# A change to a kernel

A Trainium2 kernel in raw Bass. Each change is traced through the code before it is run; then its result is given, and at the end why.

## The inputs

The reference program's inputs, by name, type and shape:

~~~text
x: float32 [4, 1024, 256]
ctx_1024: float32 [4, 154, 256]
mask_1x1xSxS2_bk0: bool [1, 1, 1024, 154]
L0_xattn_Wq: float32 [256, 256]
L0_xattn_Wk: float32 [256, 256]
L0_xattn_Wv: float32 [256, 256]
L0_xattn_Wo: float32 [256, 256]
L0_xattn_bo: float32 [256]
L0_ffn_weight: float32 [256, 256]
L0_ffn_bias: float32 [256]
~~~

## The kernel

This version passes the check below. Parts that the changes do not touch are left out, as marked.

~~~python
from contextlib import ExitStack
import concourse.bass as bass
from concourse import mybir
ALU = mybir.AluOpType
ACT = mybir.ActivationFunctionType
X = mybir.AxisListType.X
XY = mybir.AxisListType.XY
F32 = mybir.dt.float32
F16 = mybir.dt.float16
BF16 = mybir.dt.bfloat16
F8 = mybir.dt.float8e4
I32 = mybir.dt.int32
U8 = mybir.dt.uint8
RMAX = bass.bass_isa.ReduceOp.max
P = 128
H = 16
DK = 16
NP = H // 2
G = H // 4
T = 4
R = P * T
LW = 32
KR = 97 + H
KM = 97
NEG = -60000.0
EPS = 1e-5
RS = 64.0
SB = 2
MB = 3
ZX = 10
ZX_0 = 7
ZC = 14
LAG = 3
NU = T * NP
EARLY = 26
WITH = (2, 2, 3, 2, 1, 2, 1, 3, 1, 2, 3, 2, 5, 2, 1, 0, 0, 0, 0, 0)
WITH_0 = (0, 1, 2, 2, 2, 2, 1, 3, 1, 5, 3, 2, 2, 3, 2, 1, 0, 0, 0, 0)
MZ = 15
CH = 5
NC = G * CH
def units(with_z, z, part=0, parts=1):
    lo, n = sum(with_z[:z]), with_z[z]
    return range(lo + n * part // parts, lo + n * (part + 1) // parts)
def at(k, per, plus=0):
    return k[0] * (2 * per) + (k[1] * per + plus)
def ahead(k, d):
    n = k[1] + d
    return (k[0] + n // 2, n % 2)
def first(k, d=0):
    return isinstance(k[0], int) and 2 * k[0] + k[1] - d < 0
def xattn_ffn(nc, x, ctx, mask, wq, wk, wv, wo, bo, wf, bf, out):
    B, S, D = x.shape
    SK = ctx.shape[1]
    C = D // P
    L = SK - P
    KP = P + LW
    CT = SK // 2
    NB = B * S // R
    VB = H * LW + G * P
    ST = S // R
    assert D == C * P and D == H * DK and 0 < L <= LW and ST == 2 and CT * 2 == SK and NB == 2 * B
    x_rows = x.rearrange("b (s p t) c -> (b s) p t c", p=P, t=T)
    out_rows = out.rearrange("b (s p t) c -> (b s) p t c", p=P, t=T)
    mask_rows = mask.rearrange("a h (s p t) k -> p s t (a h k)", p=P, t=T)
    q_dram = nc.dram_tensor("q_dram", (2, 2, D, R), F16, kind="Internal").ap()
    k_dram = nc.dram_tensor("k_dram", (2, D, B * KP), F16, kind="Internal").ap()
    s_dram = nc.dram_tensor("s_dram", (H * R,), F32, kind="Internal").ap()
    r_dram = nc.dram_tensor("r_dram", (2, H * R), F16, kind="Internal").ap()
    with ExitStack() as stack:
        def sb(name, shape, dt):
            return stack.enter_context(nc.sbuf_tensor(name, shape, dt))
        def sem(name):
            return stack.enter_context(nc.semaphore(name))
# ... lines 74 to 88 left out
        v_now = sb("v_now", [P, VB], F32)
        mask_in = sb("mask_in", [P, ST * T, SK], U8)
        row_keep = sb("row_keep", [P, ST * T], F32)
        col_part = sb("col_part", [P, SK], F32)
# ... lines 93 to 112 left out
        o_t = sb("o_t", [P, 2, G, R], F32)
# ... lines 114 to 122 left out
        x1 = sb("x1", [P, T, D], F32)
# ... lines 124 to 126 left out
        rs_c = sb("rs_c", [P, 2, T], F32)
        xq = sb("xq", [P, T, D], F8)
        xq_t = sb("xq_t", [P, C, R], BF16)
        x1_bf = sb("x1_bf", [P, T, D], F32)
        ff = sb("ff", [P, T, D], F16)
        y = sb("y", [P, 2, T, D], F32)
        raw = p_t[:].rearrange("p a c r -> p (a c r)")
        NW = C * D
        w_raw = raw[:, 0:4 * NW].rearrange("p (i o n) -> p i o n", i=4, o=C)
# ... lines 136 to 140 left out
        ctx_in = y[0:CT].rearrange("p a t c -> p (a t) c")
# ... lines 142 to 144 left out
        ctx_t = spare[:, 0:C * B * SK].rearrange("p (c k) -> p c k", c=C)
        keep = spare[:, C * B * SK:C * B * SK + ST * T * SK].rearrange("p (t k) -> p t k", k=SK)
        ps = stack.enter_context(nc.psum_tensor("ps", [P, 8, 512], F32))
        SC, OB, MX, GP = 0, SB, SB + 1, SB + 1 + MB
# ... lines 149 to 152 left out
        ctx_in_s = sem("ctx_in_s")
        w_in = [sem(f"w_in{i}") for i in range(5)]
# ... lines 155 to 208 left out
        pv_done = sem("pv_done")
        ot_out = sem("ot_out")
        a_in = [sem("a_in0"), sem("a_in1")]
        sums_sent = sem("sums_sent")
# ... lines 213 to 224 left out
        lnc_pool = sem("lnc_pool")
        xq_ready = sem("xq_ready")
        xqt_done = sem("xqt_done")
        xqt_out = sem("xqt_out")
        x1bf_ready = sem("x1bf_ready")
        ff_done = sem("ff_done")
        ff_out = sem("ff_out")
        y_ready = sem("y_ready")
# ... lines 233 to 236 left out
            sem(f"past_{e}") for e in ("sp", "pool", "act", "dve", "pe"))
        LAST = (B - 1, 1)
        block = stack.enter_context(nc.Block())
        @block.sync
        def _(sp):
            def load_x_a(k):
                if not first(k, 2):
                    sp.wait_ge(xn_ready, at(k, 1, -1))
                sp.sem_inc(past_sp, 1)
                sp.dma_start(x_a[:, k[1]], x_rows[bass.ds(at(k, 1), 1)].rearrange("s p t c -> p (s t) c")
                             ).then_inc(x_a_in[k[1]], 16)
            def send_q(k):
                sp.wait_ge(qhi_out, at(k, C, C))
                sp.wait_ge(qlo_out, at(k, C, C))
                for n, part in enumerate((q_hi, q_lo)):
                    sp.dma_start(q_dram[k[1], n].rearrange("(c p) r -> p c r", p=P), part[:]).then_inc(q_sent, 16)
            def stack_q(k, half):
                sp.wait_ge(q_sent, at(k, 32, 32))
                if not first(k, 2):
                    sp.sem_inc(past_sp, 1)
                    sp.wait_ge(sc_done, at(k, NC, (half - 3) * NC // 2))
                for n, part in enumerate((0, 0, 1)):
                    sp.dma_start(q_st[32 * n:32 * n + 32, k[1], 4 * half:4 * half + 4],
                                 q_dram[k[1], part].rearrange("(p d) r -> d p r", d=32)[:, 4 * half:4 * half + 4]
                                 ).then_inc(q_stacked[k[1]][half], 16)
            def stack_m(k):
                sp.wait_ge(mt_out, at(k, 1, 1))
                sp.dma_start(q_st[KM:KR, k[1]], m_t[:, None, :].to_broadcast([H, NP, R])).then_inc(m_stacked[k[1]], 16)
            def outputs(k, g):
                sp.wait_ge(ot_out, at(k, G, g + 1))
                if g == 0 and not first(k, 2):
                    sp.sem_inc(past_sp, 1)
                    sp.wait_ge(at_ready, at(k, C, -C))
                sp.dma_start(a_raw[64 * (g % 2):64 * (g % 2) + 64, k[1], g // 2], o_t[0:P:2, k[1], g]
                             ).then_inc(a_in[k[1]], 16)
            def gather_sums(k):
                sp.wait_ge(ot_out, at(k, G, G))
                sp.dma_start(s_dram.rearrange("(g i r) -> i g r", i=4, r=R), o_t[1:P:32, k[1]]
                             ).then_inc(sums_sent, 16)
                sp.wait_ge(sums_sent, at(k, 16, 16))
                if not first(k, 1):
                    sp.sem_inc(past_sp, 1)
                    sp.wait_ge(recip, at(k, 1))
                sp.dma_start(sums[:, :], s_dram.rearrange("(p w) -> p w", p=P)).then_inc(sums_in, 16)
            def send_reciprocals(k):
                sp.wait_ge(rs_split, at(k, 2, 2))
                sp.dma_start(r_dram.rearrange("i (p w) -> p i w", p=P), rs_16[:]).then_inc(rs_sent, 16)
                sp.wait_ge(rs_sent, at(k, 16, 16))
                if not first(k, 1):
                    sp.sem_inc(past_sp, 1)
                    sp.wait_ge(rs_spread, at(k, C))
                sp.dma_start(rs_row[:, :], r_dram.rearrange("i (h r) -> (i h) r", r=R)).then_inc(rsrow_in, 16)
            def keys_of(b):
                return k_all[:].rearrange("r p s b k -> r (p s) (b k)")[:, :, bass.ds(b * KP, KP)]
            def half_of(keys, half):
                return keys[:, NP * half:NP * half + NP]
            def k_max_for(b, half):
                sp.dma_start(half_of(k_max[:].rearrange("r p s k -> r (p s) k"), half), half_of(keys_of(b), half)
                             ).then_inc(kmax_in[half], 16)
            def k_now_for(b, half):
                sp.dma_start(half_of(k_now[:].rearrange("r p s k -> r (p s) k"), half), half_of(keys_of(b), half)
                             ).then_inc(know_in[half], 16)
            def v_now_for(b, half):
                W = VB // 4
                sp.dma_start(v_now[:].rearrange("p (m n) -> p m n", m=2)[:, :, W * half:W * half + W],
                             v_all[:].rearrange("p b (m n) -> p (b m) n", m=2)[:, bass.ds(b * 2, 2),
                                                                              W * half:W * half + W]
                             ).then_inc(vnow_in[half], 16)
            sp.dma_start(mask_in[:, :, :].rearrange("p (s t) k -> p s t k", s=ST), mask_rows
                         ).then_inc(mask_in_s, 16)
            load_x_a((0, 0))
            sp.dma_start(w_raw[:, 0], wq.rearrange("(o p) n -> p o n", p=P)).then_inc(w_in[0], 16)
            load_x_a((0, 1))
            sp.wait_ge(one_made, 1)
            sp.dma_start(q_st[KM - 1:KM].rearrange("c i p r -> c (i p) r"),
                         one_row[0:1, None, :].to_broadcast([1, 2 * NP, R])).then_inc(q_ones, 16)
            sp.dma_start(q_st[KM:KR, 0, 0:NP // 2], one_row[:, None, :].to_broadcast([H, NP // 2, R])
                         ).then_inc(q_ones, 16)
            sp.dma_start(bo_all[:, :], bass.AP(bo.tensor, 0, [[0, P], [1, D]])).then_inc(bias_in, 16)
            sp.dma_start(bf_all[:, :], bass.AP(bf.tensor, 0, [[0, P], [1, D]])).then_inc(bias_in, 16)
            sp.wait_ge(k_ones_made, 1)
            sp.wait_ge(k_zeroed, 2)
            sp.dma_start(k_max[KM:KR].rearrange("r p s k -> r (p s) k"), k_ones).then_inc(ones_sent, 16)
            for b in range(B):
                sp.dma_start(k_all[KM:KR, :, :, b].rearrange("r p s k -> r (p s) k"), k_ones).then_inc(ones_sent, 16)
            sp.wait_ge(khi_out, 2 * C)
            sp.wait_ge(klo_out, 2 * C)
            for n, part in enumerate((k_hi, k_lo)):
                sp.dma_start(k_dram[n].rearrange("(c p) k -> p c k", p=P),
                             part[:].rearrange("p c b k -> p c (b k)")).then_inc(k_sent, 16)
            sp.wait_ge(k_sent, 32)
            for s in range(2):
                for n, part in enumerate((0, 1, 0)):
                    row = 32 * n + DK * s
                    sp.dma_start(k_max[row:row + DK, :, s],
                                 k_dram[part].rearrange("(p s d) k -> s d p k", s=2, d=DK)[s][:, :, 0:KP]
                                 ).then_inc(kmax_built, 16)
            sp.wait_ge(neg_made, 1)
            sp.dma_start(k_max[KM - 1:KM].rearrange("r p s k -> r (p s) k"),
                         bass.AP(neg_row[:].tensor, 0, [[KP, 1], [0, NP * 2], [1, KP]])).then_inc(kmax_built, 16)
            stack_q((0, 0), 0)
            stack_q((0, 0), 1)
            for s in range(2):
                for n, part in enumerate((0, 1, 0)):
                    row = 32 * n + DK * s
                    sp.dma_start(k_all[row:row + DK, :, s].rearrange("r p b k -> r p (b k)"),
                                 k_dram[part].rearrange("(p s d) k -> s d p k", s=2, d=DK)[s]).then_inc(k_built, 16)
            sp.dma_start(k_all[KM - 1:KM].rearrange("r p s b k -> r (p s b) k"),
                         bass.AP(neg_row[:].tensor, 0, [[KP, 1], [0, B * NP * 2], [1, KP]])).then_inc(k_built, 16)
            sp.wait_ge(k_built, 16 * 7)
            sp.wait_ge(ones_sent, 16 * (1 + B))
            for k in ((1, 0), (1, 1)):
                load_x_a(k)
            k_now_for(0, 0)
            sp.wait_ge(v_built, 2 + 4)
            sp.wait_ge(v_ones, 5)
            v_now_for(0, 0)
            send_q((0, 1))
            sp.wait_ge(q_ones, 32)
            sp.wait_ge(mhalf_out, 1)
            sp.dma_start(q_st[KM:KM + H // 2, 0, 0:NP // 2], m_t[0:H // 2, None, :].to_broadcast([H // 2, NP // 2, R])
                         ).then_inc(mhalf_stacked, 16)
            stack_q((0, 1), 0)
            k_now_for(0, 1)
            v_now_for(0, 1)
            stack_q((0, 1), 1)
            sp.wait_ge(mt_out, 1)
            sp.dma_start(q_st[KM:KR, 0, NP // 2:NP], m_t[:, None, :].to_broadcast([H, NP // 2, R])
                         ).then_inc(m_stacked[0], 16)
            def step(k, more=2, back=True):
                j, n, a = ahead(k, -1), ahead(k, 1), ahead(k, 2)
                if more > 1 and not first(k, 2):
                    load_x_a(a)
                if more > 0 and not first(k, 1):
                    stack_q(n, 1)
                if back and k[1] == 0:
                    sp.wait_ge(sc_done, at(k, NC))
                    sp.sem_inc(past_sp, 1)
                    k_now_for(k[0], 1)
                if back:
                    outputs(j, 3)
                    gather_sums(j)
                if back and k[1] == 0:
                    sp.wait_ge(pv_done, at(k, G))
                    sp.sem_inc(past_sp, 1)
                    v_now_for(k[0], 1)
                outputs(k, 0)
                if back:
                    send_reciprocals(j)
                if more > 1 and k[1] == 0:
                    sp.wait_ge(max_done, at(n, NU, NU // 2))
                    sp.sem_inc(past_sp, 1)
                    k_max_for(a[0], 0)
                if more > 0 and k[1] == 1:
                    sp.wait_ge(sc_done, at(k, NC, NC // 2))
                    sp.sem_inc(past_sp, 1)
                    k_now_for(n[0], 0)
                if more > 1:
                    send_q(a)
                outputs(k, 1)
                if more > 0 and k[1] == 1:
                    sp.wait_ge(pv_done, at(k, G, G // 2))
                    sp.sem_inc(past_sp, 1)
                    v_now_for(n[0], 0)
                if more > 0:
                    stack_m(n)
                if more > 1:
                    stack_q(a, 0)
                if more > 1 and k[1] == 0:
                    sp.wait_ge(max_done, at(n, NU, NU))
                    sp.sem_inc(past_sp, 1)
                    k_max_for(a[0], 1)
                outputs(k, 2)
            step((0, 0), back=False)
            step((0, 1))
            with sp.Fori(1, B - 1) as h:
                step((h, 0))
                step((h, 1))
            step((B - 1, 0), more=1)
            step(LAST, more=0)
            outputs(LAST, 3)
            gather_sums(LAST)
            send_reciprocals(LAST)
            for u in range(C):
                sp.wait_ge(y_last, u + 1)
                sp.dma_start(out_rows[NB - 1, :, 2 * u:2 * u + 2], y[:, 1, 2 * u:2 * u + 2]).then_inc(last_stored, 16)
            sp.wait_ge(last_stored, 16 * C)
        @block.gpsimd
        def _(pool):
# ... lines 426 to 434 left out
            def ln_a(k):
# ... lines 436 to 441 left out
                pool.wait_ge(lna_pool, at(k, 3, 2))
                nc.gpsimd.tensor_tensor(rs_a[:, 2], rs_a[:, 1], ve_a[:, 1], ALU.mult).then_inc(lna_pool, 1)
                pool.wait_ge(lna_pool, at(k, 3, 3))
                if not first(k, 1):
# ... lines 446 to 451 left out
            def load_x_c(k):
                if not first(k, 2):
                    pool.wait_ge(xbo_ready, at(k, 1, -1))
                    pool.sem_inc(past_pool, 1)
                pool.dma_start(x_c[:, k[1]], x_rows[bass.ds(at(k, 1), 1)].rearrange("s p t c -> p (s t) c")
                               ).then_inc(x_c_in[k[1]], 16)
            def residual(k):
                pool.wait_ge(bias_in, 32)
                pool.wait_ge(x_c_in[k[1]], at((k[0], 0), 8, 16))
                if not first(k, 1):
                    pool.wait_ge(x1_ready, at(k, C))
                nc.gpsimd.tensor_tensor(x_bo[:], x_c[:, k[1]], bo_all[:, None, :].to_broadcast([P, T, D]),
                                        ALU.add).then_inc(xbo_ready, 1)
            def ln_c(k):
                pool.wait_ge(lnc_stats, at(k, 1, 1))
                if not first(k, 1):
                    pool.wait_ge(xq_ready, at(k, T))
                nc.gpsimd.tensor_tensor(rs_c[:, 0], ve_c[:, 0], half[:, :], ALU.pow).then_inc(lnc_pool, 1)
                pool.wait_ge(lnc_pool, at(k, 2, 1))
                nc.gpsimd.tensor_tensor(rs_c[:, 1], rs_c[:, 0], ve_c[:, 1], ALU.mult).then_inc(lnc_pool, 1)
            def add_bias(k):
                pool.wait_ge(x1_ready, at(k, C, C))
                if not first(k, 1):
                    pool.wait_ge(y_ready, at(k, 1, 1))
                nc.gpsimd.tensor_tensor(x1_bf[:], x1[:], bf_all[:, None, :].to_broadcast([P, T, D]), ALU.add
                                        ).then_inc(x1bf_ready, 1)
            def finish(k):
                pool.wait_ge(x1bf_ready, at(k, 1, 1))
                pool.wait_ge(ff_out, at(k, C, C))
                nc.gpsimd.tensor_tensor(y[:, k[1]], x1_bf[:], ff[:], ALU.add).then_inc(y_ready, 1)
                pool.wait_ge(y_ready, at(k, 1, 2))
                pool.sem_inc(past_pool, 1)
                pool.dma_start(out_rows[bass.ds(at(k, 1), 1)].rearrange("s p t c -> p (s t) c"), y[:, k[1]]
                               ).then_inc(stored[k[1]], 16)
# ... lines 486 to 506 left out
            def step(k, more=2, back=2):
                if more > 1:
                    ln_a(ahead(k, 2))
                load_x_c(k)
                if back > 1:
                    finish(ahead(k, -2))
                if back > 0:
                    residual(ahead(k, -1))
                    ln_c(ahead(k, -1))
                    add_bias(ahead(k, -1))
                if back > 1:
                    i = ahead(k, -2)
                    pool.wait_ge(stored[i[1]], at((i[0], 0), 8, 16))
            step((0, 0), back=0)
            step((0, 1), back=1)
            with pool.Fori(1, B - 1) as h:
                step((h, 0))
                step((h, 1))
            step((B - 1, 0), more=1)
            step(LAST, more=0)
            residual(LAST)
            ln_c(LAST)
            finish(ahead(LAST, -1))
            add_bias(LAST)
            pool.wait_ge(stored[0], 16 * B)
            pool.wait_ge(stored[1], 16 * (B - 1))
        @block.scalar
        def _(act):
            act.dma_start(w_raw[:, 1], wk.rearrange("(o p) n -> p o n", p=P)).then_inc(w_in[1], 16)
            act.dma_start(ctx_in, ctx.rearrange("b (u r) c -> r (b u) c", u=2)).then_inc(ctx_in_s, 16)
            for i, w in ((2, wv), (3, wo)):
                act.dma_start(w_raw[:, i], w.rearrange("(o p) n -> p o n", p=P)).then_inc(w_in[i], 16)
            act.dma_start(wf_raw, wf.rearrange("(o p) n -> p o n", p=P)).then_inc(w_in[4], 16)
            def evacuate(n, dst, src):
                act.wait_ge(pro_pe, n)
                nc.scalar.activation(dst, src, ACT.Copy).then_inc(pro_act, 1)
            def weight_out(n, i, bank):
                evacuate(n, w_t[:, i].rearrange("p c n -> p (c n)"), ps[:, bank])
            act.wait_ge(pool_const, 3)
            nc.scalar.activation(k_ones, ident[0:H, 0:H, None].to_broadcast([H, H, KP]), ACT.Copy
                                 ).then_inc(k_ones_made, 1)
            weight_out(1, 1, 0)
            for n in range(4):
                c, s = n // 2, n % 2
                evacuate(2 + n, ctx_t[:, c, s * 2 * SK:(s + 1) * 2 * SK], ps[:, 1 + n, 0:2 * SK])
            weight_out(6, 0, 5)
            for n in range(2 * C):
                c, s = n // 2, n % 2
                act.wait_ge(kt_done, n + 1)
                nc.scalar.activation(k_hi[:, c, 2 * s:2 * s + 2, 0:SK],
                                     ps[:, n, 0:2 * SK].rearrange("p (b k) -> p b k", b=2), ACT.Copy
                                     ).then_inc(khi_out, 1)
            def x_transposed(k):
                for c in range(C):
                    act.wait_ge(xt_done, at(k, C, c + 1))
                    if not first(k, 1) and c == 0:
                        act.wait_ge(q_done, at(k, C))
                    nc.scalar.activation(xn_t[:, c], ps[:, GP + c], ACT.Copy).then_inc(xt_out, 1)
            def q_high(k, c):
                act.wait_ge(q_done, at(k, C, c + 1))
                if not first(k, 1) and c == 0:
                    act.wait_ge(q_sent, at(k, 32))
                nc.scalar.activation(q_hi[:, c], ps[:, GP + c], ACT.Copy).then_inc(qhi_out, 1)
            def max_transposed(k):
                act.wait_ge(mt_done, at(k, 1, 1))
                if not first(k, 1):
                    j = ahead(k, -1)
                    act.wait_ge(m_stacked[j[1]], at((j[0], 0), 8, 16))
                nc.scalar.activation(m_t[:, :], ps[0:H, MX + NU % MB], ACT.Copy).then_inc(mt_out, 1)
            def exps(k, n):
                g = n // CH
                if n % CH == 0 and (not first(k, 1) or g >= 2):
                    act.wait_ge(pv_done, at(k, G, g - 1))
                act.wait_ge(sc_done, at(k, NC, n + 1))
                nc.scalar.activation(p_t[:, g % 2, n % CH], ps[:, SC + n % SB], ACT.Exp, scale=DK ** -0.5
                                     ).then_inc(exp_done, 1)
            def heads_out(k, g):
                act.wait_ge(pv_done, at(k, G, g + 1))
                if g == 0 and not first(k, 2):
                    act.wait_ge(a_in[k[1]], at((k[0], 0), 8 * G))
                    act.wait_ge(sums_sent, at(k, 16, -16))
                nc.scalar.activation(o_t[:, k[1], g], ps[:, OB], ACT.Copy).then_inc(ot_out, 1)
            def quantised_transposed(k):
                for c in range(C):
                    act.wait_ge(xqt_done, at(k, C, c + 1))
                    nc.scalar.activation(xq_t[:, c], ps[:, GP + c], ACT.Copy).then_inc(xqt_out, 1)
            def layer_out(k):
                for u in range(C):
                    act.wait_ge(ff_done, at(k, C, u + 1))
                    if not first(k, 1) and u == 0:
                        act.wait_ge(y_ready, at(k, 1, 1))
                    nc.scalar.activation(ff[:, 2 * u:2 * u + 2].rearrange("p t c -> p (t c)"), ps[:, GP + u],
                                         ACT.Copy).then_inc(ff_out, 1)
            def quantise(k, t):
                if t == 0:
                    act.wait_ge(lnc_pool, at(k, 2, 2))
                    act.sem_inc(past_act, 1)
                nc.scalar.activation(xq[:, t], x1[:, t], ACT.Identity, bias=rs_c[:, 1, t:t + 1],
                                     scale=rs_c[:, 0, t:t + 1], saturate=False).then_inc(xq_ready, 1)
            x_transposed((0, 0))
            weight_out(7, 2, 4)
            weight_out(8, 3, 5)
            for c in range(C):
                q_high((0, 0), c)
# ... lines 611 to 623 left out
            x_transposed((0, 1))
            for c in range(C):
                q_high((0, 1), c)
            act.wait_ge(mhalf_done, 1)
            nc.scalar.activation(m_t[0:H // 2, :], ps[0:H // 2, SC], ACT.Copy).then_inc(mhalf_out, 1)
            def step(k, more=2, back=2):
                i, j, n, a = ahead(k, -2), ahead(k, -1), ahead(k, 1), ahead(k, 2)
                zx = ZX if back > 1 else ZX_0
                for z in range(NC):
                    exps(k, z)
                    if z == 2 and back == 1 and first(k, 2):
                        act.wait_ge(wf_done, 1)
                        nc.scalar.activation(wf_t[:].rearrange("p c n -> p (c n)"), wf_ps, ACT.Copy
                                             ).then_inc(wf_out, 1)
                    if z == 1 and back == 0:
                        act.wait_ge(mhalf_stacked, 16)
                        max_transposed(k)
                    if z == 2 and back > 0:
                        heads_out(j, G - 1)
                    if z in (0, 1, 2, 3) and back > 1:
                        quantise(i, z)
                    if z == 5 and back > 1:
                        quantised_transposed(i)
                    if z == 7 and back > 1:
                        layer_out(i)
                    if z % CH == 2 and z > CH:
                        heads_out(k, z // CH - 1)
                    if z == zx and more > 1:
                        x_transposed(a)
                    if z in (zx + 2, zx + 3) and more > 1:
                        q_high(a, z - zx - 2)
                    if z == MZ and more > 0:
                        max_transposed(n)
            step((0, 0), back=0)
            step((0, 1), back=1)
            with act.Fori(1, B - 1) as h:
                step((h, 0))
                step((h, 1))
            step((B - 1, 0), more=1)
            step(LAST, more=0)
            heads_out(LAST, G - 1)
            for t in range(T):
                quantise(ahead(LAST, -1), t)
            quantised_transposed(ahead(LAST, -1))
            layer_out(ahead(LAST, -1))
            for t in range(T):
                quantise(LAST, t)
            quantised_transposed(LAST)
            layer_out(LAST)
        @block.vector
        def _(dve):
            def row_stats(src, stats, done, t):
                nc.vector.bn_stats(stats[:, t], src[:, t]).then_inc(done, 1)
            def row_moments(k, stats, mv, done):
                for t in range(T):
                    dve.wait_ge(done, at(k, 2 * T, t + 1))
                    dve.sem_inc(past_dve, 1)
                    nc.vector.bn_aggr(mv[:, t], stats[:, t]).then_inc(done, 1)
                dve.wait_ge(done, at(k, 2 * T, 2 * T))
            def stats_a(k, t):
                if t == 0:
                    dve.wait_ge(x_a_in[k[1]], at((k[0], 0), 8, 16))
                row_stats(x_a[:, k[1]], st_a, lna_dve, t)
            def moments_a(k):
                row_moments(k, st_a, mv_a, lna_dve)
                if not first(k, 1):
                    dve.wait_ge(lna_pool, at(k, 3))
                nc.vector.tensor_scalar(ve_a[:, 0], mv_a[:, :, 1], EPS, None, ALU.add)
                nc.vector.tensor_scalar(ve_a[:, 1], mv_a[:, :, 0], -1.0, None, ALU.mult
                                        ).then_inc(lna_stats, 1)
            def q_low(k, c):
                dve.wait_ge(qhi_out, at(k, C, c + 1))
                if not first(k, 1) and c == 0:
                    dve.wait_ge(q_sent, at(k, 32))
                nc.vector.tensor_tensor(q_lo[:, c], ps[:, GP + c], q_hi[:, c], ALU.subtract
                                        ).then_inc(qlo_out, 1)
            def maxima(k, u):
                if u == 0 and not first(k, 1):
                    dve.wait_ge(mt_done, at(k, 1))
                p, t = u // T, u % T
                dve.wait_ge(max_done, at(k, NU, u + 1))
                nc.vector.tensor_reduce(m_neg[:, t, 2 * p:2 * p + 2],
                                        ps[:, MX + u % MB, 0:2 * SK].rearrange("p (s k) -> p s k", s=2),
                                        X, ALU.max, negate=True).then_inc(max_red, 1)
            def reciprocals(k):
                dve.wait_ge(sums_in, at(k, 16, 16))
                nc.vector.reciprocal(rsum[:, :], sums[:, :]).then_inc(recip, 1)
                dve.wait_ge(recip, at(k, 1, 1))
                if not first(k, 1):
                    dve.wait_ge(rs_sent, at(k, 16))
                nc.vector.tensor_copy(rs_16[:, 0], rsum[:, :]).then_inc(rs_split, 1)
                dve.wait_ge(rs_split, at(k, 2, 1))
                nc.vector.tensor_tensor(rs_16[:, 1], rsum[:, :], rs_16[:, 0], ALU.subtract).then_inc(rs_split, 1)
            def normalise(k):
                dve.wait_ge(a_in[k[1]], at((k[0], 0), 8 * G, 16 * G))
                if not first(k, 1):
                    dve.wait_ge(wo_done, at(k, C))
                for c in range(C):
                    dve.wait_ge(rs_spread, at(k, C, c + 1))
                    nc.vector.tensor_tensor(a_t[:, c], ps[:, GP + c], a_raw[:, k[1], c], ALU.mult
                                            ).then_inc(at_ready, 1)
            def add_residual(k, u):
                dve.wait_ge(xbo_ready, at(k, 1, 1))
                dve.wait_ge(wo_done, at(k, C, u + 1))
                if u == 0 and not first(k, 1):
                    dve.wait_ge(x1bf_ready, at(k, 1))
                nc.vector.tensor_tensor(x1[:, 2 * u:2 * u + 2].rearrange("p t c -> p (t c)"), ps[:, GP + u],
                                        x_bo[:, 2 * u:2 * u + 2].rearrange("p t c -> p (t c)"), ALU.add
                                        ).then_inc(x1_ready, 1)
            def stats_c(k, t):
                if t % 2 == 0:
                    dve.wait_ge(x1_ready, at(k, C, t // 2 + 1))
                    dve.sem_inc(past_dve, 1)
                row_stats(x1, st_c, lnc_dve, t)
            def moments_c(k):
                row_moments(k, st_c, mv_c, lnc_dve)
                if not first(k, 1):
                    dve.wait_ge(lnc_pool, at(k, 2))
                nc.vector.tensor_scalar(ve_c[:, 0], mv_c[:, :, 1], EPS, None, ALU.add)
                nc.vector.tensor_scalar(ve_c[:, 1], mv_c[:, :, 0], -1.0, None, ALU.mult
                                        ).then_inc(lnc_stats, 1)
            def quantise_weight():
                dve.wait_ge(w_in[4], 16)
                nc.vector.tensor_scalar(wf_small, wf_raw, 240.0, -240.0, ALU.min, ALU.max)
                nc.vector.tensor_scalar(wf_big, wf_raw, 448.0, -448.0, ALU.min, ALU.max).then_inc(wf_dve, 1)
# ... lines 749 to 752 left out
                dve.wait_ge(wf_dve, 2)
                nc.vector.tensor_scalar(wf_big, wf_8[:, 1], 2.0, None, ALU.mult).then_inc(wf_dve, 1)
                dve.wait_ge(wf_dve, 3)
                nc.vector.tensor_tensor(wf_big, wf_big, wf_8[:, 0], ALU.subtract)
                nc.vector.tensor_tensor(wf_small, wf_raw, wf_raw, ALU.mult).then_inc(wf_dve, 1)
                dve.wait_ge(wf_dve, 4)
                nc.vector.tensor_scalar(wf_small, wf_small, 256.0, None, ALU.is_ge).then_inc(wf_dve, 1)
                dve.wait_ge(wf_dve, 5)
                nc.vector.tensor_tensor(wf_small, wf_small, wf_big, ALU.mult).then_inc(wf_dve, 1)
                dve.wait_ge(wf_dve, 6)
                nc.vector.tensor_tensor(wf_q, wf_8[:, 0], wf_small, ALU.add).then_inc(wf_dve, 1)
            nc.vector.memset(k_hi[:, :, :, SK:KP], 0.0)
            nc.vector.memset(k_lo[:, :, :, SK:KP], 0.0)
# ... lines 766 to 788 left out
            dve.wait_ge(mask_pool, 1)
            nc.vector.memset(neg_row[:, SK:KP], NEG)
            nc.vector.tensor_scalar(neg_row[:, 0:SK], col_keep[0:1, :], -NEG, NEG, ALU.mult, ALU.add
                                    ).then_inc(neg_made, 1)
            nc.vector.tensor_tensor(keep, keep, col_keep[:, None, :].to_broadcast([P, ST * T, SK]),
                                    ALU.subtract).then_inc(mask_dve, 1)
            dve.wait_ge(mask_dve, 4)
            nc.vector.tensor_reduce(own_part[:, :], keep, XY, ALU.min, negate=True).then_inc(mask_dve, 1)
            nc.vector.tensor_scalar(mask_own[:, :, 0:SK], keep, -NEG, None, ALU.mult).then_inc(mask_dve, 1)
            for c in range(C):
                q_low((0, 0), c)
# ... lines 800 to 808 left out
            def step(k, more=2, back=2):
                j, n, a = ahead(k, -1), ahead(k, 1), ahead(k, 2)
                zx = ZX if back > 1 else ZX_0
                for z in range(NC):
                    if z == 0 and not back:
                        for u in range(EARLY, NU):
                            maxima(k, u)
                    for u in units(WITH if back > 1 else WITH_0, z) if more > 0 else ():
                        maxima(n, u)
                    zs = zx - 8 if back > 1 else 0
                    if zs <= z < zs + T and more > 1:
                        stats_a(a, z - zs)
                        if z == zs + T - 1:
                            moments_a(a)
                    if z == 8 and back:
                        reciprocals(j)
                    if z in (zx + 2, zx + 3) and more > 1:
                        q_low(a, z - zx - 2)
                    if z == ZC and back and more > 0:
                        normalise(j)
                    if z in (ZC + 1, ZC + 2) and back and more > 0:
                        u = z - ZC - 1
                        add_residual(j, u)
                        for t in (2 * u, 2 * u + 1):
                            stats_c(j, t)
                    if z == ZC + 3 and back and more > 0:
                        moments_c(j)
            step((0, 0), back=0)
            step((0, 1), back=1)
            with dve.Fori(1, B - 1) as h:
                step((h, 0))
                step((h, 1))
            step((B - 1, 0), more=1)
            step(LAST, more=0)
            for k in (ahead(LAST, -1), LAST):
                normalise(k)
                for u in range(C):
                    if k == LAST and u == 0:
                        dve.wait_ge(xq_ready, T * (NB - 1))
                    add_residual(k, u)
                    for t in (2 * u, 2 * u + 1):
                        stats_c(k, t)
                    if k != LAST and u == 0:
                        reciprocals(LAST)
                moments_c(k)
            dve.wait_ge(x1bf_ready, NB)
            for u in range(C):
                dve.wait_ge(ff_out, C * (NB - 1) + u + 1)
                nc.vector.tensor_tensor(y[:, 1, 2 * u:2 * u + 2], x1_bf[:, 2 * u:2 * u + 2], ff[:, 2 * u:2 * u + 2],
                                        ALU.add).then_inc(y_last, 1)
        @block.tensor
        def _(pe):
            pe.wait_ge(pool_const, 3)
            def transpose_weight(i, bank):
                pe.wait_ge(w_in[i], 16)
                for c in range(C):
                    for o in range(C):
                        last = nc.tensor.transpose(ps[:, bank, c * D + o * P:c * D + o * P + P],
                                                   w_raw[:, i, o, c * P:c * P + P], ident[:, :])
                last.then_inc(pro_pe, 1)
            transpose_weight(1, 0)
            pe.wait_ge(ctx_in_s, 16)
            for n in range(4):
                c, s = n // 2, n % 2
                for t in range(4):
                    last = nc.tensor.transpose(ps[:, 1 + n, t * CT:(t + 1) * CT],
                                               ctx_in[:, 4 * s + t, c * P:c * P + P], ident[0:CT, 0:CT])
                last.then_inc(pro_pe, 1)
            transpose_weight(0, 5)
            def transpose_x(k):
                pe.wait_ge(xn_ready, at(k, 1, 1))
                if not first(k, 4):
                    pe.wait_ge(ff_out, at(k, C, -3 * C))
                elif not first(k, 3):
                    pe.wait_ge(wf_out, 1)
                elif not first(k, 1):
                    pe.wait_ge(qlo_out, at(k, C))
                for c in range(C):
                    for t in range(T):
                        last = nc.tensor.transpose(ps[:, GP + c, t * P:t * P + P],
                                                   xn[:, t, c * P:c * P + P], ident[:, :])
                    last.then_inc(xt_done, 1)
            def project_q(k, c, parts=(0, 1)):
                if c == 0 and 0 in parts:
                    pe.wait_ge(xt_out, at(k, C, C))
                if c == 0 and first(k, 1):
                    pe.wait_ge(pro_act, 6)
                for i in parts:
                    last = nc.tensor.matmul(ps[:, GP + c], w_t[:, 0, i, c * P:c * P + P], xn_t[:, i],
                                            start=i == 0, stop=i == C - 1)
                if C - 1 in parts:
                    last.then_inc(q_done, 1)
            def transpose_m(k):
                pe.wait_ge(max_red, at(k, T * NP, T * NP))
                for t in range(T):
                    last = nc.tensor.transpose(ps[0:H, MX + NU % MB, t * P:t * P + P], m_neg[:, t], ident[:, :])
                last.then_inc(mt_done, 1)
            def write_out(own):
                def row_scores(k, u):
# ... lines 908 to 921 left out
                    elif u >= MB:
                        pe.wait_ge(max_red, at(k, NU, u - MB + 1))
                    dst = ps[:, MX + u % MB, 0:2 * SK]
                    last = nc.tensor.matmul(dst, q_st[0:KM, k[1], p, t * P:t * P + P],
                                            k_max[0:KM, p, :, 0:SK], start=True, stop=not own)
                    if own:
                        last = nc.tensor.matmul(
                            dst, ident16[:, :],
                            mask_own[:, T * k[1] + t, None, 0:SK].to_broadcast([P, 2, SK]),
                            start=False, stop=True)
                    last.then_inc(max_done, 1)
# ... lines 933 to 956 left out
                def values(k, n):
                    g, c = n // CH, n % CH
                    if c == 0:
                        if not first(k, 1) or g > 0:
                            pe.wait_ge(ot_out, at(k, G, g))
                        if g % 2 == 0:
                            pe.wait_ge(vnow_in[g // 2], at((k[0], 0), 8, 16))
# ... lines 964 to 968 left out
                    else:
                        nc.tensor.matmul(ps[:, OB], v_now[:, H * LW + g * P:H * LW + (g + 1) * P],
                                         p_t[:, g % 2, c], start=False, stop=True).then_inc(pv_done, 1)
                def spread_reciprocals(k, emptied, count):
                    if first(k, 1):
                        pe.wait_ge(spread_made, 1)
                    pe.wait_ge(rsrow_in, at(k, 16, 16))
                    pe.wait_ge(emptied, count)
                    for c in range(C):
                        nc.tensor.matmul(ps[:, GP + c], spread[:, c], rs_row[:, :], start=True, stop=True
                                         ).then_inc(rs_spread, 1)
                def output(k, u):
                    if u == 0:
                        pe.wait_ge(at_ready, at(k, C, C))
                    for t in (2 * u, 2 * u + 1):
                        for c in range(C):
                            last = nc.tensor.matmul(ps[:, GP + u, (t % 2) * D:(t % 2 + 1) * D],
                                                    a_t[:, c, t * P:t * P + P], w_t[:, 3, c, :],
                                                    start=c == 0, stop=c == C - 1)
                    last.then_inc(wo_done, 1)
                def transpose_xq(k):
                    pe.wait_ge(xq_ready, at(k, T, T))
                    pe.sem_inc(past_pe, 1)
                    for c in range(C):
                        for t in range(T):
                            last = nc.tensor.matmul(ps[:, GP + c, t * P:t * P + P], xq[:, t, c * P:c * P + P],
                                                    ident8[:, :], start=True, stop=True)
                        last.then_inc(xqt_done, 1)
                def layer(k):
                    pe.wait_ge(xqt_out, at(k, C, C))
                    for u in range(C):
                        for t in (2 * u, 2 * u + 1):
                            for c in range(C):
                                last = nc.tensor.matmul(ps[:, GP + u, (t % 2) * D:(t % 2 + 1) * D],
                                                        xq_t[:, c, t * P:t * P + P], wf_t[:, c, :],
                                                        start=c == 0, stop=c == C - 1)
                        last.then_inc(ff_done, 1)
                def step(k, more=2, back=2):
                    i, j, n, a = ahead(k, -2), ahead(k, -1), ahead(k, 1), ahead(k, 2)
                    zx = ZX if back > 1 else ZX_0
                    for z in range(NC):
                        scores(k, z)
                        if z == 0 and back == 0:
                            for u in range(EARLY, NU):
                                row_scores(k, u)
                        if z == 1 and back == 0:
                            transpose_m(k)
                        def search(part):
                            for u in units(WITH if back > 1 else WITH_0, z, part, 3) if more > 0 else ():
                                row_scores(n, u)
                        search(0)
                        if z == 5 and back > 1:
                            transpose_xq(i)
                        if z == 7 and back > 1:
                            layer(i)
                        if z == zx and more > 1:
                            transpose_x(a)
                        if z in (zx + 2, zx + 3) and more > 1:
                            project_q(a, z - zx - 2, (0,))
                        search(1)
                        if z in (zx + 2, zx + 3) and more > 1:
                            project_q(a, z - zx - 2, (1,))
                        search(2)
                        if more > 0 and z == MZ:
                            transpose_m(n)
                        if z == ZC and back > 0 and more > 0:
                            if more > 1:
                                spread_reciprocals(j, qlo_out, at(a, C, C))
                            else:
                                spread_reciprocals(j, ff_out, at(j, C))
                        if z in (ZC + 1, ZC + 2) and back > 0 and more > 0:
                            output(j, z - ZC - 1)
                        if z == 2 and back == 1 and first(k, 2):
                            pe.wait_ge(wf_dve, 7)
                            pe.wait_ge(qlo_out, at(n, C, C))
                            for c in range(C):
                                for o in range(C):
                                    last = nc.tensor.transpose(wf_ps[:, c * D + o * P:c * D + o * P + P],
                                                               wf_q[:, o, c * P:c * P + P], identb[:, :])
                            last.then_inc(wf_done, 1)
                        for v in {LAG % CH: (), (LAG + 1) % CH: (z - LAG - 1, z - LAG)}.get(z % CH, (z - LAG,)):
                            if v >= 0:
                                values(k, v)
                            elif back > 0:
                                values(j, NC + v)
# ... lines 1054 to 1073 left out
                for k, emptied, count in ((ahead(LAST, -1), ff_out, C * (NB - 2)), (LAST, x1_ready, C * (NB - 1))):
                    spread_reciprocals(k, emptied, count)
                    for u in range(C):
                        output(k, u)
                pe.wait_ge(x1_ready, C * NB)
                for k in (ahead(LAST, -1), LAST):
                    if k == LAST:
                        pe.wait_ge(ff_out, C * (NB - 1))
                    transpose_xq(k)
                    layer(k)
# ... lines 1084 to 1122 left out
_OUT = ((4, 1024, 256), "float32")
_INS = ["x", "ctx_1024", "mask_1x1xSxS2_bk0", "L0_xattn_Wq", "L0_xattn_Wk", "L0_xattn_Wv", "L0_xattn_Wo",
        "L0_xattn_bo", "L0_ffn_weight", "L0_ffn_bias"]
def kernel(**inputs):
# ... lines 1127 to 1132 left out
    for name in _INS:
        a = _np.ascontiguousarray(inputs[name])
        arrays[f"in_{name}_dram"] = a
        args.append(nc.dram_tensor(f"in_{name}_dram", a.shape, _mybir.dt.from_np(a.dtype), kind="ExternalInput").ap())
    dt = _mybir.dt.from_np(_np.dtype(_OUT[1]))
    args.append(nc.dram_tensor("out_dram", _OUT[0], dt, kind="ExternalOutput").ap())
# ... lines 1139 to 1142 left out
~~~

## The check

Each version is built for the chip and then run in the instruction-level simulator with its race detector on. The run must end, and the outputs must be finite and agree with the reference within bounds. A version can fail by a data race, a semaphore race, a deadlock, NaN or inf, wrong values, a read of memory that it has not written, or a refusal by the build. The simulator fills memory that was never written with NaN and refuses most reads of bytes that still belong to an earlier tile. The race detector takes semaphore waits and drains, with what follows from them, as order. Queue order serves between TensorE's matmuls and transposes, except in the row-tile case below; on another engine it does not order a compute instruction's write after an earlier compute instruction's read, whatever the distance. It also counts as data races, when nothing orders them, two engines on one PSUM bank and 32-partition quadrant, reads included; two matmuls from different row tiles of one tiling mode into one bank and quadrant; and two Pool instructions in which different Q7 cores both read or both write the same 16 partitions, the cores being counted from each operand's start partition. A wait on an engine's compute instruction covers its earlier compute instructions. Most reads of SBUF or PSUM bytes last written under another tensor's name are refused, padding included.

## Change 1, to the kernel above

~~~diff
--- before.py
+++ after.py
@@ -28,13 +28,13 @@
 SB = 2
 MB = 3
 ZX = 10
-ZX_0 = 7
+ZX_0 = 10
 ZC = 14
 LAG = 3
 NU = T * NP
 EARLY = 26
-WITH = (2, 2, 3, 2, 1, 2, 1, 3, 1, 2, 3, 2, 5, 2, 1, 0, 0, 0, 0, 0)
-WITH_0 = (0, 1, 2, 2, 2, 2, 1, 3, 1, 5, 3, 2, 2, 3, 2, 1, 0, 0, 0, 0)
+WITH = (1, 2, 3, 2, 1, 2, 1, 3, 1, 2, 3, 2, 5, 2, 2, 0, 0, 0, 0, 0)
+WITH_0 = (0, 0, 2, 2, 2, 2, 2, 3, 2, 2, 3, 2, 5, 3, 2, 0, 0, 0, 0, 0)
 MZ = 15
 CH = 5
 NC = G * CH
@@ -304,8 +304,8 @@
                              ).then_inc(vnow_in[half], 16)
             sp.dma_start(mask_in[:, :, :].rearrange("p (s t) k -> p s t k", s=ST), mask_rows
                          ).then_inc(mask_in_s, 16)
+            sp.dma_start(w_raw[:, 0], wq.rearrange("(o p) n -> p o n", p=P)).then_inc(w_in[0], 16)
             load_x_a((0, 0))
-            sp.dma_start(w_raw[:, 0], wq.rearrange("(o p) n -> p o n", p=P)).then_inc(w_in[0], 16)
             load_x_a((0, 1))
             sp.wait_ge(one_made, 1)
             sp.dma_start(q_st[KM - 1:KM].rearrange("c i p r -> c (i p) r"),
@@ -334,6 +334,7 @@
             sp.wait_ge(neg_made, 1)
             sp.dma_start(k_max[KM - 1:KM].rearrange("r p s k -> r (p s) k"),
                          bass.AP(neg_row[:].tensor, 0, [[KP, 1], [0, NP * 2], [1, KP]])).then_inc(kmax_built, 16)
+            load_x_a((1, 0))
             stack_q((0, 0), 0)
             stack_q((0, 0), 1)
             for s in range(2):
@@ -345,17 +346,15 @@
                          bass.AP(neg_row[:].tensor, 0, [[KP, 1], [0, B * NP * 2], [1, KP]])).then_inc(k_built, 16)
             sp.wait_ge(k_built, 16 * 7)
             sp.wait_ge(ones_sent, 16 * (1 + B))
-            for k in ((1, 0), (1, 1)):
-                load_x_a(k)
             k_now_for(0, 0)
             sp.wait_ge(v_built, 2 + 4)
             sp.wait_ge(v_ones, 5)
             v_now_for(0, 0)
-            send_q((0, 1))
             sp.wait_ge(q_ones, 32)
             sp.wait_ge(mhalf_out, 1)
             sp.dma_start(q_st[KM:KM + H // 2, 0, 0:NP // 2], m_t[0:H // 2, None, :].to_broadcast([H // 2, NP // 2, R])
                          ).then_inc(mhalf_stacked, 16)
+            send_q((0, 1))
             stack_q((0, 1), 0)
             k_now_for(0, 1)
             v_now_for(0, 1)
@@ -363,6 +362,7 @@
             sp.wait_ge(mt_out, 1)
             sp.dma_start(q_st[KM:KR, 0, NP // 2:NP], m_t[:, None, :].to_broadcast([H, NP // 2, R])
                          ).then_inc(m_stacked[0], 16)
+            load_x_a((1, 1))
             def step(k, more=2, back=True):
                 j, n, a = ahead(k, -1), ahead(k, 1), ahead(k, 2)
                 if more > 1 and not first(k, 2):
@@ -532,8 +532,8 @@
             pool.wait_ge(stored[1], 16 * (B - 1))
         @block.scalar
         def _(act):
+            act.dma_start(ctx_in, ctx.rearrange("b (u r) c -> r (b u) c", u=2)).then_inc(ctx_in_s, 16)
             act.dma_start(w_raw[:, 1], wk.rearrange("(o p) n -> p o n", p=P)).then_inc(w_in[1], 16)
-            act.dma_start(ctx_in, ctx.rearrange("b (u r) c -> r (b u) c", u=2)).then_inc(ctx_in_s, 16)
             for i, w in ((2, wv), (3, wo)):
                 act.dma_start(w_raw[:, i], w.rearrange("(o p) n -> p o n", p=P)).then_inc(w_in[i], 16)
             act.dma_start(wf_raw, wf.rearrange("(o p) n -> p o n", p=P)).then_inc(w_in[4], 16)
@@ -545,10 +545,10 @@
             act.wait_ge(pool_const, 3)
             nc.scalar.activation(k_ones, ident[0:H, 0:H, None].to_broadcast([H, H, KP]), ACT.Copy
                                  ).then_inc(k_ones_made, 1)
-            weight_out(1, 1, 0)
             for n in range(4):
                 c, s = n // 2, n % 2
-                evacuate(2 + n, ctx_t[:, c, s * 2 * SK:(s + 1) * 2 * SK], ps[:, 1 + n, 0:2 * SK])
+                evacuate(1 + n, ctx_t[:, c, s * 2 * SK:(s + 1) * 2 * SK], ps[:, 1 + n, 0:2 * SK])
+            weight_out(5, 1, 0)
             weight_out(6, 0, 5)
             for n in range(2 * C):
                 c, s = n // 2, n % 2
@@ -642,11 +642,11 @@
                         heads_out(j, G - 1)
                     if z in (0, 1, 2, 3) and back > 1:
                         quantise(i, z)
-                    if z == 5 and back > 1:
+                    if z == 5 and more > 0 and back > 1:
                         quantised_transposed(i)
-                    if z == 7 and back > 1:
+                    if z == 7 and more > 0 and back > 1:
                         layer_out(i)
-                    if z % CH == 2 and z > CH:
+                    if z % CH == 2 and z > CH and more > 0:
                         heads_out(k, z // CH - 1)
                     if z == zx and more > 1:
                         x_transposed(a)
@@ -661,12 +661,12 @@
                 step((h, 1))
             step((B - 1, 0), more=1)
             step(LAST, more=0)
-            heads_out(LAST, G - 1)
+            act.wait_ge(ff_done, C * (NB - 2))
             for t in range(T):
                 quantise(ahead(LAST, -1), t)
             quantised_transposed(ahead(LAST, -1))
             layer_out(ahead(LAST, -1))
-            for t in range(T):
+            for t in range(T // 2):
                 quantise(LAST, t)
             quantised_transposed(LAST)
             layer_out(LAST)
@@ -839,7 +839,25 @@
                 step((h, 0))
                 step((h, 1))
             step((B - 1, 0), more=1)
-            step(LAST, more=0)
+            def heads_out(g):
+                dve.wait_ge(pv_done, G * (NB - 1) + g + 1)
+                if g == 0:
+                    dve.wait_ge(a_in[1], 16 * G * (B - 1))
+                    dve.wait_ge(sums_sent, 16 * (NB - 2))
+                nc.vector.tensor_copy(o_t[:, 1, g], ps[:, OB]).then_inc(ot_out, 1)
+            for c in range(C):
+                dve.wait_ge(xqt_done, C * (NB - 3) + c + 1)
+                nc.vector.tensor_copy(xq_t[:, c], ps[:, GP + c]).then_inc(xqt_out, 1)
+            for u in range(C):
+                dve.wait_ge(ff_done, C * (NB - 3) + u + 1)
+                if u == 0:
+                    dve.wait_ge(y_ready, NB - 3 + 1)
+                nc.vector.tensor_copy(ff[:, 2 * u:2 * u + 2].rearrange("p t c -> p (t c)"), ps[:, GP + u]
+                                      ).then_inc(ff_out, 1)
+            heads_out(0)
+            reciprocals(ahead(LAST, -1))
+            for g in range(1, G):
+                heads_out(g)
             for k in (ahead(LAST, -1), LAST):
                 normalise(k)
                 for u in range(C):
@@ -851,6 +869,10 @@
                     if k != LAST and u == 0:
                         reciprocals(LAST)
                 moments_c(k)
+            dve.wait_ge(lnc_pool, 2 * NB)
+            for t in range(T // 2, T):
+                nc.vector.tensor_scalar(xq[:, t], x1[:, t], rs_c[:, 0, t:t + 1], rs_c[:, 1, t:t + 1], ALU.mult, ALU.add,
+                                        saturate=False).then_inc(xq_ready, 1)
             dve.wait_ge(x1bf_ready, NB)
             for u in range(C):
                 dve.wait_ge(ff_out, C * (NB - 1) + u + 1)
@@ -866,7 +888,6 @@
                         last = nc.tensor.transpose(ps[:, bank, c * D + o * P:c * D + o * P + P],
                                                    w_raw[:, i, o, c * P:c * P + P], ident[:, :])
                 last.then_inc(pro_pe, 1)
-            transpose_weight(1, 0)
             pe.wait_ge(ctx_in_s, 16)
             for n in range(4):
                 c, s = n // 2, n % 2
@@ -874,6 +895,7 @@
                     last = nc.tensor.transpose(ps[:, 1 + n, t * CT:(t + 1) * CT],
                                                ctx_in[:, 4 * s + t, c * P:c * P + P], ident[0:CT, 0:CT])
                 last.then_inc(pro_pe, 1)
+            transpose_weight(1, 0)
             transpose_weight(0, 5)
             def transpose_x(k):
                 pe.wait_ge(xn_ready, at(k, 1, 1))
~~~

### Trace

Step 1. The hunks in order.
- Constants: ZX_0 goes from 7 to 10, and WITH and WITH_0 change. This touches the z slots of row_scores, maxima, transpose_x and project_q.
- Sync prologue: the load of w_raw[:, 0] goes before load_x_a((0, 0)). load_x_a((1, 0)) moves up, load_x_a((1, 1)) moves down, and send_q((0, 1)) goes after the `mhalf_stacked` DMA.
- Scalar prologue: ctx_in goes before wk, and the evacuations are renumbered over pro_pe (banks 1-4 first, then 0 and 5).
- Scalar steps: with more=0, quantised_transposed(i), layer_out(i) and heads_out(k, 0..2) are gone.
- Scalar tail: heads_out(LAST, 3) is replaced by a wait on ff_done, and quantise(LAST) covers only t = 0, 1.
- Vector tail: step(LAST) is replaced by copies into xq_t, ff and o_t, plus reciprocals(6). Later it writes xq[:, 2:4].
- Tensor prologue: transpose_weight(1, 0) goes after the ctx transposes.

Sizes used below: B=4, NB=8, C=2, G=4, T=4, NU=32, NC=20. Tiles are numbered 0 to 7, and LAST is 7.

Step 2. Do the lists still sum to NU=32? WITH is 1+2+3+2+1+2+1+3+1+2+3+2+5+2+2 = 32. WITH_0 is 2+2+2+2+2+3+2+2+3+2+5+3+2 = 32. Vector and tensor use the same lists, and both end at z=14, before transpose_m at MZ=15. The counts hold.

Step 3. ZX_0=10: transpose_x(a) runs at z=10 and project_q at 12 and 13. q_high and q_low use the same slots. spread_reciprocals at z=14 waits for `qlo_out, at(a, C, C)`, which vector reaches at z=13, before normalise at 14. For tile 3, transpose_x waits for wf_out 1, made at z=2 of step 1. No cycle appears. The waits inside row_scores and scores are partly left out.

Step 4. Sync moves. load_x_a((1, 0)) waits for xn_ready 1 and load_x_a((1, 1)) for xn_ready 2, both from the layer norms of tiles 0 and 1. Does the late load_x_a((1, 1)) block its consumer? It stands behind mt_out 1, which scalar gives at z=1 of step 0 after mhalf_stacked 16. stats_a of tile 3 is only in step 1. send_q((0, 1)) now follows mhalf_out, which scalar issues after q_high of tile 1. Its waits are qhi_out 4 and qlo_out 4, and stack_q still follows it. No printed wait leads back to it.

Step 5. Prologue evacuations. Tensor now increments pro_pe 1-4 for ctx, 5 for weight 1 (bank 0) and 6 for weight 0 (bank 5). Scalar waits `evacuate(1 + n, ...)`, then 5, then 6, with matching banks. The first project_q still waits for pro_act 6. The key projection's wait is left out.

Step 6. What did vector's step(LAST, more=0) do? Only reciprocals(6), at z=8; everything else needs more > 0 or back == 0. The new tail calls it once, so nothing is lost.

Step 7. Vector takes tile 5's xq_t copy: xqt_done 2·5+c+1 = 11, 12. The old at(5, 2, c+1) is the same. ff_done 11, 12 matches too. y_ready 6 equals at(5, 1, 1), and finish(4) itself waits for at(4, 1, 2) = 6, so the previous ff has been read. Can two engines' increments of xqt_out or ff_out be confused? xqt_done 11 comes after layer(4) waited for xqt_out 10. y_ready 6 comes after finish(4) waited for ff_out 10. Scalar's increments for tile 6 need xqt_done 13, and then ff_done 13 with y_ready 7. Both engines' increments are separated.

Step 8. Heads on vector: pv_done 28+g+1, a_in[1] 192 and sums_sent 96 equal the old at() values. Tensor's values(7) waits ot_out before reusing OB, so the bank has one user at a time. Is there a circle with sync? outputs(6,3) and gather_sums(6) need only scalar's heads_out(6,3) at z=2, ot_out 28, and recip 6. heads_out(0) precedes reciprocals(6), and outputs(7,0) precedes send_reciprocals(6). No circle.

Step 9. Scalar tail, tile 6. quantise(6) overwrites xq, which transpose_xq(5) read. The new `act.wait_ge(ff_done, C * (NB - 2))` is 12, made by layer(5), which follows transpose_xq(5) on tensor's queue. That closes this overwrite, which had lost its xqt_done wait on scalar.

Step 10. The other overwrite: vector writes xq[:, 2] and xq[:, 3] for tile 7. The earlier reader is transpose_xq(6) on tensor, `matmul(..., xq[:, t, c * P:c * P + P], ident8...)`. It reads all four t for both c. Scalar's half, t = 0, 1, follows quantised_transposed(6), which waits for xqt_done 14. What does vector wait for?
- normalise(7): a_in[1], wo_done 14, rs_spread 15 and 16.
- add_residual(7): xq_ready 28, xbo_ready 8, wo_done 15 and 16, x1bf_ready 7.
- stats_c and moments_c: x1_ready, its own lnc_dve, lnc_pool 14.
- last: `dve.wait_ge(lnc_pool, 2 * NB)`, 16.

xqt_done 14, ff_done 14 and ff_out 14 are not among these.

Step 11. Does lnc_pool 16 bring the order through Pool? ln_c(7) waits for lnc_stats 8 and `xq_ready, at(k, T)` = 28. The latter says quantise(6) has written xq, not that tensor has read it. Pool's tail is residual(7), ln_c(7), then finish(6). finish(6), which waits for ff_out 14, comes after ln_c(7). Pool's last earlier ff_out wait is finish(5), 12.

Does tensor's own order bring it? Its tail runs spread and output for 6 and 7 (wo_done 16), then `pe.wait_ge(x1_ready, C * NB)` = 16, then transpose_xq(6), layer(6) and transpose_xq(7). Every tensor increment vector has waited for comes before transpose_xq(6). x1_ready 16 is vector's own increment, releasing tensor and not holding vector.

So after x1_ready 16 two chains run free. One is transpose_xq(6) reading xq. The other is vector's statistics, Pool's two operations and the xq[:, 2:4] write. The architecture page of the Trainium skill says engines run in parallel and are ordered only through semaphores. The statistics may take longer than the matmuls, but that is timing, not order. This is an unordered read and write of the same SBUF bytes, on every schedule the detector sees.

Step 12. Remaining places. Tensor's transpose_xq(7) waits for xq_ready 32, which needs both engines' increments. The waits at 28 are satisfied before either engine's tile-7 increments can begin, since both need lnc_pool 16. This count is sound. tensor_scalar takes [P, 1] fp32 scalars from rs_c with x1 in SBUF, legal for Vector. Whether the builder takes `saturate=False` there is not shown by a printed line.

Step 13. Weighing. The prologue moves, lists, copied waits and the scalar ff_done guard hold. The one fault is certain in the ordering graph: vector's write of xq[:, 2:4] for tile 7 against tensor's read in transpose_xq(6). Values may well be right in simulated time, so the expected report is a data race on xq. The keyword's acceptance by the build remains a small alternative.

Verdict before the run: it fails with a data race (chance of passing: 5 in 100).

### Result

The version failed with a data race.

~~~text
RaceCondition: Single-core race (core 0)
WRITE(xq) without proper synchronization with prior op READ(xq) which is PE instruction #1067, but this WRITE is only synchronized with PE instructions through #1064.
Prior Instruction I-6924 :  PE Matmult out=[dt.float32@ps_set+3328:[[4096, 128], [1, 128]]] in=[dt.float8e4@ident8_set:[[128, 128], [1, 128]], dt.float8e4@xq_set+512:[[1024, 128], [1, 128]]] start_tensor_calc=True stop_tensor_calc=True tile_size=(128, 128) tile_position=(0, 0) 
Current Instruction I-2632 : DVE TensorScalarPtr wait:S[lnc_pool]>=16 out=[dt.float8e4@xq_set+512:[[1024, 128], [1, 256]]] in=[dt.float32@x1_set+512:[[1024, 128], [1, 256]], dt.float32@rs_c_set+2:[[8, 128], [1, 1]], dt.float32@rs_c_set+6:[[8, 128], [1, 1]]] op0=AluOpType.mult reverse0=False op1=AluOpType.add reverse1=False apply_transpose=False is_tensor_scalar_addr=False is_scalar_tensor_tensor=False is_tensor_tensor_scan=False negate_second_output=False  update:S[xq_ready]++1
~~~

## Trying a fix

Steps 10 and 11 found this fault. PE #1067 is a matmul of `transpose_xq` for tile 6, reading `xq` at +512 (t = 2, c = 0). The DVE `TensorScalarPtr` writes 256 elements there for tile 7, holding only `lnc_pool>=16`, which reaches PE instructions through #1064.

~~~diff
--- before.py
+++ after.py
@@ -871,4 +871,5 @@
                 moments_c(k)
             dve.wait_ge(lnc_pool, 2 * NB)
+            dve.wait_ge(xqt_done, C * (NB - 1))
             for t in range(T // 2, T):
                 nc.vector.tensor_scalar(xq[:, t], x1[:, t], rs_c[:, 0, t:t + 1], rs_c[:, 1, t:t + 1], ALU.mult, ALU.add,
~~~

`xqt_done` 14 is the second increment of `transpose_xq` for tile 6, so every read of `xq` for that tile precedes the vector write. Tensor needs `x1_ready` 16 and `xq_ready` 28 first; neither needs the delayed writes, so no circle arises. Count 15 needs `xq_ready` 32, which includes those writes, so it cannot come early. The main risk is a second fault hidden so far, perhaps in the shared `xq_ready` or in lines left out. Chance of passing: 87 in 100.

The patched version passed the check.

The pass confirms that the wait for `xqt_done` 14 closes the reported race, and no second fault showed behind it; the patched version was not run on a chip. The patch cures the fault and keeps the split of `xq` between Scalar and Vector. It gives up the overlap of Vector's write with the tile-6 `transpose_xq`, which the read makes necessary.

## Why change 1 failed

The rule that decides the case, that only semaphores order engines, is in the Trainium skill's architecture page, which calls unsynced access a real hazard. In the passing kernel Scalar wrote all four parts of the last tile's `xq` after `quantised_transposed(ahead(LAST, -1))`, whose wait on `xqt_done` protected them. In the changed version Vector writes two of the parts with no such wait, so a chip could overwrite tile 6's values before they are read. This was not tried on a chip.

The trace in hindsight. Steps 10 and 11 decided it, and they hold. The counts 12, 14, 16, 28, 96 and 192 recompute. In step 12 the reason given for the waits at 28 fits Pool and Vector. Tensor's own wait for `xq_ready` 28 was not ordered before Vector's tile-7 increments, but it was safe, because those come after the increments it counts. Step 12's open doubt about `saturate=False` is settled for the build, since the `TensorScalarPtr` was built and simulated. Steps 3 and 5 leaned partly on left-out lines; the patched version's pass shows no failure there in the simulator.

To carry over. When part of a buffer's writes move to another engine, check that each new write is ordered after the last read, by the reader's completion semaphore or by a later increment that follows from the read, as `ff_done` 12 does for Scalar; a wait showing that the previous contents were written, such as `xq_ready` 28, does not show they were read.
